# Adaptive-LayerNorm block with windowed and routed attention, squared-ReLU MLP and spiking output

A Trainium2 kernel in raw Bass, and a series of changes to it. Each change is traced through the code, then its result is given.

The kernel walks eight batches, each in 24 attention slots: 16 windowed ("light") and 8 routed ("heavy"). Every engine runs its own unrolled instruction stream, and counting semaphores are what order the streams. For each step pe writes `ps_scores`, dve takes the row minimum, act writes the exponentials to one of five `probs` buffers and normalizes them, pe transposes them in `turn`, act copies them to `probsT`, pe multiplies by the values in `attend`, and dve's `copy_out` sums the result out of PSUM. The steps are skewed, so each slot holds stages of several neighbouring steps. Unit tables such as `SLOT_UNITS` place the projection and MLP matmuls among the slots; most units alternate between two PSUM banks guarded by `filled` and `drained`, while pool and sp handle row scaling, scattering and transfers.

## The inputs

The reference program's inputs, by name, type and shape:

~~~text
L0_attn_x: float32 [8, 512, 256]
L0_attn_gamma_h: float32 [256]
L0_attn_wq_h: float32 [256, 512]
L0_attn_wkv_h: float32 [256, 1024]
L0_attn_wo_h: float32 [512, 256]
L0_attn_ln_g: float32 [256]
L0_attn_ln_b: float32 [256]
L0_attn_wqkv_l: float32 [256, 1536]
L0_attn_wo_l: float32 [512, 256]
L0_attn_rt_q: float32 [256]
L0_attn_rt_kv: float32 [256]
L0_ffn_W_fc: float32 [1024, 256]
L0_ffn_W_proj: float32 [256, 1024]
L0_c: float32 [8, 256]
L0_wmod: float32 [256, 1536]
~~~

## The kernel

This version passes the check below. Parts that the changes do not touch are left out, as marked.

~~~python
from contextlib import ExitStack
import numpy as np
import concourse.bass as bass
from concourse import mybir
F32 = mybir.dt.float32
F32R = mybir.dt.float32r
BF16 = mybir.dt.bfloat16
I32 = mybir.dt.int32
ALU = mybir.AluOpType
ACT = mybir.ActivationFunctionType
AX = mybir.AxisListType
P = 128
B, N, D = 8, 512, 256
H, DH = 8, 64
INNER = H * DH
W = 64
SEL = 256
F = 4 * D
STEPS = 5
T = N // P
KD = D // P
PAIRS = H // 2
NW = N // W
FT = F // P
WF_HIGH = 3 * KD
LOW_PARTS = 3 * KD + 1
LIGHT = PAIRS * T
HEAVY = PAIRS * (SEL // P)
SLOTS = LIGHT + HEAVY
SCALE = DH ** -0.5
BANKS = 2
SLOT_UNITS = {
    0: [("HT", 0), ("K", 1), ("HT", 1)],
    1: [("V", 3), ("HO", 0)],
    2: [("HO", 1)],
    3: [("Q", 2)],
    4: [("K", 2), ("LO", 3)],
    5: [("Q", 3)],
    6: [("K", 3)],
    7: [("HV", 1)],
    8: [("HV", 0)],
    9: [("Z3", 0), ("Z3", 1), ("HQ", 0)],
    10: [("HK", 0), ("FC", 0)],
    11: [("FC", 1), ("SR", 0)],
    12: [("FC", 2), ("YA", 0)],
    13: [("FC", 3), ("YA", 1)],
    14: [("FC", 4), ("YA", 2), ("RK", 0), ("SR", 1)],
    15: [("FC", 5), ("YA", 3)],
    16: [("HQ", 1), ("FC", 6), ("YA", 4)],
    17: [("HK", 1), ("FC", 7), ("YA", 5)],
    18: [("YA", 6), ("ZT", 0), ("ZT", 1), ("RK", 1)],
    19: [("YA", 7), ("NQ", 0)],
    20: [("NK", 0), ("NV", 0)],
    21: [("LO", 0), ("NV", 1)],
    22: [("LO", 1), ("NQ", 1)],
    23: [("LO", 2), ("NV", 2)],
}
LAST_ORDER = [*range(LIGHT // 2), *range(LIGHT, SLOTS)] + [p * T + m for m in range(T) for p in (2, 3)]
LAST_UNITS = {
    0: [("HT", 0), ("K", 1), ("HT", 1)],
    1: [("V", 3), ("HO", 0), ("HO", 1)],
    2: [("HQ", 0)],
    3: [("HK", 0), ("LO", 3)],
    4: [("HV", 1)],
    5: [("HQ", 1)],
    6: [("HK", 1)],
    7: [("HV", 0)],
    8: [("Z3", 0), ("Z3", 1)],
    9: [("FC", 0), ("Q", 2)],
    10: [("FC", 1), ("K", 2)],
    11: [("FC", 2), ("YA", 0)],
    12: [("FC", 3), ("YA", 1)],
    13: [("Q", 3), ("FC", 4), ("YA", 2)],
    14: [("K", 3)],
    15: [("FC", 5), ("YA", 3)],
    16: [("FC", 6), ("YA", 4)],
    17: [("FC", 7), ("YA", 5)],
    18: [("HX", 0), ("HX", 1)],
    19: [("YA", 6), ("YA", 7)],
    20: [("LX", 0)],
    22: [("LX", 1)],
}
FIRST_UNITS = {8: [("WF", 0)], 9: [("WF", 1)], 10: [("WF", 2)], 11: [("WF", 3), ("WP", 0)], 12: [("WP", 1)],
               13: [("WP", 2), ("WP", 3)]}
FIRST_WEIGHTS = [u for units in FIRST_UNITS.values() for u in units]
EARLIER_UNITS = [(k, i) for k in ("HO", "Z3", "FC", "YA") for i in range(FT)] + [("LO", T - 1)]
PROJECTED_AHEAD = [("NQ", 1), ("NV", 0), ("NV", 1), ("NV", 2)]
def slot_units(slot, first, last):
    if last:
        return LAST_UNITS.get(slot, [])
    units = [u for u in SLOT_UNITS[slot] if not (first and u in EARLIER_UNITS)]
    return units + FIRST_UNITS.get(slot, []) if first else units
def slot_at(position, last):
    return LAST_ORDER[position] if last and 0 <= position < SLOTS else position % SLOTS
def iteration_units(first, last):
    return [u for s in range(SLOTS) for u in slot_units(s, first, last)]
SEGMENTS = {
# ... lines 98 to 108 left out
BANKED = {s: [u for u in units if u[0] != "YA"] for s, units in SEGMENTS.items()}
USES = {s: [len(u[k::BANKS]) for k in range(BANKS)] for s, u in BANKED.items()}
# ... lines 111 to 127 left out
THRESHOLDS = spike_thresholds()
# ... lines 129 to 138 left out
def chunk_tokens(segment, i):
    if segment == "tail":
        half, f = divmod(i, FT)
        return f, slice(half * N // 2, (half + 1) * N // 2)
    return i, slice(0, N)
def norm_tokens(segment, i):
    half, k = divmod(i, KD)
    tiles = half_tiles(half if segment == "tail" else None)
    return k, tiles, slice(tiles.start * P, tiles.stop * P)
def half_tiles(half):
    return range(T) if half is None else range(half * T // 2, (half + 1) * T // 2)
def score_columns(s, part):
    if s >= LIGHT:
        return 0, SEL
    m = s % T
    return (W if m == 0 and part == 0 else 0), (2 * W if m == T - 1 and part == 1 else 3 * W)
def probs_columns(s, part):
    lo, hi = score_columns(s, part)
    first = part * SEL if s >= LIGHT else (1 - part) * 3 * W
    return slice(first + lo, first + hi)
def probs_buffer(n):
    return n % (T + 1)
def adaln_block_kernel(nc, x, gamma_h, wq_h, wkv_h, wo_h, ln_g, ln_b, wqkv_l, wo_l, rt_q, rt_kv,
                       w_fc, w_proj, c, wmod, out):
    with ExitStack() as ctx:
        def sb(name, shape, dt=F32):
            return ctx.enter_context(nc.sbuf_tensor(name, shape, dt))
        def sem(name):
            return ctx.enter_context(nc.semaphore(name))
        mod_rows = nc.dram_tensor("mod_rows", [B, 4 * D], F32, kind="Internal").ap()
        sorted_rows = [nc.dram_tensor(f"sorted_rows{r}", [N, D], F32, kind="Internal").ap() for r in range(2)]
        routed_out = nc.dram_tensor("routed_out", [N, D], F32, kind="Internal").ap()
        ident = sb("ident", [P, P])
        ones_bf = sb("ones_bf", [P, 2], BF16)
        later = sb("later", [P, P], BF16)
# ... lines 174 to 239 left out
        raw_wqkv = [hid[:, :, :].rearrange("p t n -> p (t n)"),
                    probs[:, 0:3, :].rearrange("p a n -> p (a n)")]
        raw_wq = loT[:, 2:4, :]
        raw_wkv = [hid[:, 0:2, :].rearrange("p t n -> p (t n)"), v_r[:, :, :].rearrange("p t n -> p (t n)")]
        raw_wfc = [x2[:, :, :], spikes[:, :, :].rearrange("p a n -> p (a n)").rearrange("p (t d) -> p t d", t=T)]
        raw_wproj = [membrane[:, :, :].rearrange("p a n -> p (a n)"), lx[:, :, :].rearrange("p a n -> p (a n)")]
        silu = hn[0:B, 0:3, :]
        siluT = sb("siluT", [P, KD, B])
        silu_first = h1[:, 0, :].rearrange("p (k n) -> p k n", k=KD)
        mod_norm, mod_gate, gates, gates_abs = (v[0:B, i, :] for i in range(4))
        gates_sign = probsT[0:B, :]
        ps_scores = ctx.enter_context(nc.psum_tensor("ps_scores", [P, 2, 512], F32))
        ps_turned = ctx.enter_context(nc.psum_tensor("ps_turned", [P, 2, 512], F32))
        ps_pT = ps_turned[:, :, 0:SEL]
        ps_oT = ps_turned[:, :, SEL:SEL + P]
        ps_y = [ctx.enter_context(nc.psum_tensor(f"ps_y{i}", [P, 512], F32)) for i in range(2)]
        ps_unit = [ctx.enter_context(nc.psum_tensor(f"ps_unit{i}", [P, 512], F32)) for i in range(BANKS)]
        filled = [sem(f"filled{i}") for i in range(BANKS)]
        drained = [sem(f"drained{i}") for i in range(BANKS)]
        consts_made = sem("consts_made")
        zeros_made = sem("zeros_made")
        zero_rows_stored = sem("zero_rows_stored")
        x_loaded = sem("x_loaded")
        mod_a_loaded = sem("mod_a_loaded")
# ... lines 264 to 268 left out
        wr_loaded = sem("wr_loaded")
        wmlp_loaded = sem("wmlp_loaded")
        wo_loaded = sem("wo_loaded")
        exp_c = sem("exp_c")
# ... lines 273 to 333 left out
        def wait_drained(eng, segment, b, *units):
            last = {}
            for u in sorted(units, key=BANKED[segment].index):
                bank, before = bank_use(segment, b, u)
                last[bank] = before + 1
            for bank, count in last.items():
                eng.wait_ge(drained[bank], count)
        def mlp_weight(part, unit):
            kind, i = unit
            if kind == "WF":
                return wfcT[part][:, i // 2, (i % 2) * 512:(i % 2 + 1) * 512]
            return wprojT[part][:, 2 * i:2 * i + 2, :].rearrange("p a n -> p (a n)")
        def low_made_of(segment, b, i):
            if segment != "tail":
                return hid_low, FT * (b - 1) + i + 1
            return (tail_low, i // 2 + 1) if i % 2 else (hid_low, FT * (B - 1) + i // 2 + 1)
        def h2T(segment):
            return hT_whole if segment == "last" else xT
        def light_batch(segment, b, u):
            if u[0] == "LX":
                return B - 1
            return b - 1 if u == ("LO", T - 1) else b
        def x2_rows(n):
            return x2_last if n == B - 1 else x2
        def square_low(eng, segment, b, i):
# ... lines 359 to 362 left out
            if segment == "tail" and i % 2 == 0:
                square = hid_square[:, 0:N // 2]
            wait_drained(eng, segment, b, ("FC", i))
            if segment == "tail" and i == 1:
                eng.wait_ge(hid_low, FT * (B - 1))
# ... lines 368 to 383 left out
        def seal_waits(eng):
            eng.sem_inc(waits_passed, 1)
        block = ctx.enter_context(nc.Block())
        @block.sync
        def _(sp):
            sp.dma_start(silu[:, 0, :], c).then_inc(c_loaded, 16)
            def load_wmod(columns, loaded):
                for k in range(KD):
                    sp.dma_start(raw_wmod[k][:, columns], wmod[k * P:(k + 1) * P, columns]).then_inc(loaded, 16)
# ... lines 393 to 399 left out
            sp.dma_start(raw_wkv[1], wkv_h[P:2 * P, :]).then_inc(wr_loaded, 16)
            sp.wait_ge(zeros_made, 1)
            sp.dma_start(routed_out[0:SEL, :].rearrange("(p r) d -> p (r d)", p=P),
                         probs[:, T, :]).then_inc(zero_rows_stored, 16)
            sp.dma_start(wo_light[:, :, :], wo_l.rearrange("(t p) n -> p t n", p=P)).then_inc(wo_loaded, 16)
            sp.dma_start(wo_heavy[:, :, :], wo_h.rearrange("(t p) n -> p t n", p=P)).then_inc(wo_loaded, 16)
            for i in range(2):
                sp.dma_start(raw_wfc[i],
                             w_fc[i * 512:(i + 1) * 512, :].rearrange("(t p) d -> p t d", p=P)
                             ).then_inc(wmlp_loaded, 16)
                sp.dma_start(raw_wproj[i], w_proj[i * P:(i + 1) * P, :]).then_inc(wmlp_loaded, 16)
            wait_drained(sp, "setup", 0, ("MR", 2))
            sp.dma_start(raw_wq, wq_h.rearrange("(k p) n -> p k n", p=P)).then_inc(wr_loaded, 16)
            sp.wait_ge(low_made, KD)
            sp.dma_start(raw_wkv[0], wkv_h[0:P, :]).then_inc(wr_loaded, 16)
            sp.wait_ge(mod_ready, 1)
            sp.dma_start(mod_rows[:, 0:2 * D], mod_norm).then_inc(mod_stored, 16)
            sp.dma_start(mod_rows[:, 2 * D:4 * D], mod_gate).then_inc(mod_stored, 16)
            sp.wait_ge(mod_stored, 32)
            def mod_row(n, first, last):
                row = mod_rows[n:n + 1, first * D:last * D] if isinstance(n, int) else \
                    mod_rows[bass.ds(n, 1), first * D:last * D]
                return row.rearrange("a n -> (a n)").partition_broadcast(P)
            def batch(t, n):
                a = t[n:n + 1] if isinstance(n, int) else t[bass.ds(n, 1)]
                return a.rearrange("a (t p) d -> p (a t) d", p=P)
            def load_sorted(segment, n):
# ... lines 427 to 433 left out
            def store(n, half):
                sp.wait_ge(final_ready, 2 * n + half + 2)
                sp.dma_start(batch(out, n)[:, 2 * half:2 * half + 2, :],
                             spikes[:, half, :].rearrange("p (t d) -> p t d", t=2)).then_inc(out_stored, 16)
            def store_ho(segment, b, kind="HO"):
                for t in range(2):
                    wait_drained(sp, segment, b, (kind, t))
                    seal_waits(sp)
                sp.dma_start(routed_out[N - SEL:N, :].rearrange("(t p) d -> p t d", p=P),
                             ho).then_inc(ho_stored, 16)
            def iteration(segment, b, first=False, last=False):
                if not last:
                    sp.wait_ge(xT_high, 2 * b + 2)
                    sp.dma_start(xa[:, :, :], batch(x, b + 1)).then_inc(x_loaded, 16)
                    sp.wait_ge(xT_low, 2 * b + 2)
                    sp.dma_start(mod_a[:, :, :].rearrange("p a d -> p (a d)"),
                                 mod_row(b + 1, 0, 2)).then_inc(mod_a_loaded, 16)
                if not first:
                    sp.wait_ge(final_ready, 2 * b - 1)
                    sp.dma_start(gate_b[:, :], mod_row(b - 1, 3, 4)).then_inc(gate_b_loaded, 16)
                    store_ho(segment, b)
                    wait_drained(sp, segment, b, ("LO", 3))
                sp.dma_start(gate_a[:, :], mod_row(b, 2, 3)).then_inc(gate_a_loaded, 16)
                if not first:
                    sp.wait_ge(x2_ready, b)
                else:
                    wait_drained(sp, segment, b, ("WP", 3))
                sp.dma_start(lx[:, :, :], batch(x, b)).then_inc(lx_loaded, 16)
                if not last:
                    load_sorted(segment, b + 1)
                if last:
                    store_ho(segment, b, "HX")
                if not first:
                    store(b - 1, 0)
                    store(b - 1, 1)
# ... lines 469 to 479 left out
        def _(pool):
            pool.memset(ident[:, :], 0.0).then_inc(consts_made, 1)
            pool.memset(later[:, :], 1.0).then_inc(consts_made, 1)
            pool.memset(ones_bf[:, :], 1.0).then_inc(consts_made, 1)
# ... lines 484 to 489 left out
            pool.memset(veps[:, :, :], 1.0).then_inc(final_ready, 1)
            pool.memset(probs[:, T - 1:T + 1, :], 0.0).then_inc(zeros_made, 1)
            pool.wait_ge(consts_made, 6)
            pool.wait_ge(final_ready, 1)
            def rstd_of(i, chain, count, tiles=range(T)):
                ts = slice(tiles.start, tiles.stop)
                pool.tensor_scalar(veps[:, i, ts], mv[:, i, ts, 1], 1e-5, 1.0, ALU.add, ALU.mult).then_inc(chain, 1)
                pool.wait_ge(chain, count)
                return pool.tensor_tensor(rstd[:, i, ts], veps[:, i, ts], neg_half[:, ts], ALU.pow)
            def rstd1(n):
                pool.wait_ge(mv1_ready, n + 1)
                seal_waits(pool)
                rstd_of(0, pool_chain, 5 * n + 1).then_inc(rstd1_ready, 1)
            def rstd2(n):
                pool.wait_ge(mv2_ready, n + 1)
                seal_waits(pool)
                rstd_of(1, pool_chain, 5 * n + 2).then_inc(rstd2_ready, 1)
                pool.tensor_tensor(musq[:, :], mv[:, 1, :, 0], mv[:, 1, :, 0], ALU.mult).then_inc(pool_chain, 1)
                pool.wait_ge(pool_chain, 5 * n + 3)
                pool.tensor_tensor(musq[:, :], musq[:, :], mv[:, 1, :, 1], ALU.add).then_inc(pool_chain, 1)
                pool.wait_ge(pool_chain, 5 * n + 4)
                seal_waits(pool)
                pool.tensor_scalar(veps[:, 3, :], musq[:, :], float(D), 1e-24, ALU.mult, ALU.max).then_inc(pool_chain, 1)
                pool.wait_ge(pool_chain, 5 * n + 5)
                pool.tensor_tensor(rstd[:, 3, :], veps[:, 3, :], neg_half[:, :], ALU.pow).then_inc(norm_ready, 1)
            def norm_rows(segment, n):
                pool.wait_ge(h1_ready, n + 1)
                if segment == "loop":
                    wait_drained(pool, segment, n - 1, ("Z3", 1))
                pool.wait_ge(norm_ready, n + 1)
                seal_waits(pool)
                for t in range(T):
                    ins = pool.tensor_scalar(hn[:, t, :], h1[:, t, :], rstd[:, 3, t:t + 1], 1.0, ALU.mult, ALU.mult)
                ins.then_inc(hn_ready, 1)
            def scatter(segment, n, r, t):
                if t == 0:
                    wait_drained(pool, segment, n - 1, ("RK", r))
                    pool.wait_ge(hn_ready, n + 1)
                    if not (isinstance(n, int) and n == 0):
# ... lines 529 to 551 left out
            def rstd3(n, half=None):
                count = n + 1 + (half or 0)
                pool.wait_ge(mv3_ready, count)
                seal_waits(pool)
                rstd_of(2, pool_chain3, count, half_tiles(half)).then_inc(rstd3_ready, 1)
            def low_part(segment, b, k):
                wait_drained(pool, segment, b, ("ZT", k))
                pool.wait_ge(xT_high, 2 * b + k + 3)
                pool.tensor_tensor(xT[1][:, k, :], full[:, k, :], xT[0][:, k, :].bitcast(F32),
                                   ALU.subtract).then_inc(xT_low, 1)
            def add_x(segment, b, u):
# ... lines 563 to 566 left out
                wait_drained(pool, segment, b, u)
                pool.tensor_tensor(lx[:, t, :], lx[:, t, :], rows, ALU.add).then_inc(lx_ready, 1)
            def unit(segment, b, u):
                kind, i = u
                if kind == "FC":
                    if segment != "tail" or i % 2 == 0:
                        square_low(pool, segment, b, i)
                elif kind == "ZT":
                    low_part(segment, b, i)
                elif kind in ("LO", "LX"):
                    add_x(segment, b, u)
            def iteration(segment, b, first=False, last=False):
                for s in range(SLOTS):
                    for u in slot_units(s, first, last):
                        unit(segment, b, u)
                    if not last and s == 3:
                        rstd1(b + 1)
                    if not first:
                        if s == 3:
                            gather(b - 1, last)
                        if s == (6 if last else 7):
                            rstd3(b - 1)
                        if last and s == 19:
                            gather(b, True, in_tail=True)
                        if s == 23:
                            final(pool, b - 1, 0)
                    if s == 3:
                        save_rank(b)
                    if not last:
                        if s == 10:
                            rstd2(b + 1)
                        if s == 11:
                            norm_rows(segment, b + 1)
                        if 15 <= s < 15 + T:
                            scatter(segment, b + 1, 0, s - 15)
                        if 18 <= s < 18 + T:
                            scatter(segment, b + 1, 1, s - 18)
                if not first:
                    final(pool, b - 1, 1)
            rstd1(0)
            rstd2(0)
            norm_rows("start", 0)
            pool.wait_ge(low_made, KD)
            pool.memset(probs[:, 0, :], 0.0).then_inc(zeros_made, 1)
            for k in range(KD):
                low_part("start", -1, k)
            for r in range(2):
                for t in range(T):
                    scatter("start", 0, r, t)
            iteration("first", 0, first=True)
            for b in range(1, B - 1):
                iteration("loop", b)
            iteration("last", B - 1, last=True)
# ... lines 620 to 628 left out
        def _(act):
# ... lines 630 to 637 left out
            def drain(segment, b, unit):
                bank, before = bank_use(segment, b, unit)
                act.wait_ge(filled[bank], before + 1)
                return ps_unit[bank], drained[bank]
# ... lines 642 to 647 left out
            def unit(segment, b, u):
# ... lines 649 to 693 left out
                elif kind == "FC":
# ... lines 695 to 698 left out
                    elif segment in ("last", "tail"):
                        act.wait_ge(hid_low, n - 1)
                    _, cols = chunk_tokens(segment, i)
                    act.activation(hid_relu[:, i % 2, cols], ps[:, cols], ACT.Relu).then_inc(free, 1)
                    wait_drained(act, segment, b, u)
                    if i >= 2 or segment == "tail" or segment == "last":
                        act.wait_ge(hid_used, n - 1)
                    act.activation(hid_parts[0][:, i % 2, cols], hid_relu[:, i % 2, cols],
                                   ACT.Square).then_inc(hid_high, 1)
            def routed_weights(k):
                act.wait_ge(wr_loaded, 48)
                act.activation(wq_r[0][:, k, :], raw_wq[:, k, :], ACT.Copy).then_inc(high_made, 1)
                act.activation(wkv_r[0][:, k, :], raw_wkv[k], ACT.Copy).then_inc(high_made, 1)
            def exp_step(n, s):
                act.wait_ge(min_ready, n + 1)
                if isinstance(n, int) and n == 0:
                    act.wait_ge(zero_rows_stored, 16)
                    act.wait_ge(zeros_made, 2)
                for part in range(2):
                    lo, hi = score_columns(s, part)
                    ins = act.activation(probs[:, probs_buffer(n), probs_columns(s, part)],
                                         ps_scores[:, part, lo:hi], ACT.Exp,
                                         bias=row_min[:, n % 3, part:part + 1], scale=-1.0,
                                         accum_out=row_sum[:, n % 3, part:part + 1])
                ins.then_inc(exp_ready, 1)
            def normalize(n, s):
                act.wait_ge(inv_ready, n + 1)
                for part in range(2):
                    rows = probs[:, probs_buffer(n), probs_columns(s, part)]
                    ins = act.activation(rows, rows, ACT.Identity, scale=row_inv[:, n % 3, part:part + 1])
                ins.then_inc(probs_ready, 1)
            def copy_pT(n, s):
                act.wait_ge(pT_ready, n + 1)
                if not (isinstance(n, int) and n == 0):
                    act.wait_ge(oT_ready, n)
                if s < LIGHT:
                    act.activation(probsT[:, 0:6 * W].rearrange("p (i c n) -> p c i n", i=3, c=2),
                                   ps_pT[:, :, 0:3 * W].rearrange("p c (i n) -> p c i n", i=3),
                                   ACT.Copy).then_inc(pT_copied, 1)
                else:
                    act.activation(probsT[:, :].rearrange("p (c n) -> p c n", c=2), ps_pT,
                                   ACT.Copy).then_inc(pT_copied, 1)
            def iteration(segment, b, first=False, last=False):
                for s in range(SLOTS):
                    n = SLOTS * b + s
                    if first and s in (1, 2):
                        routed_weights(s - 1)
                    if not (first and s == 0):
                        copy_pT(n - 1, slot_at(s - 1, last))
                    if not (last and s + 2 >= SLOTS):
                        exp_step(n + 2, slot_at(s + 2, last))
                    for u in slot_units(s, first, last):
                        unit(segment, b, u)
                    if not (last and s + 1 >= SLOTS):
                        normalize(n + 1, slot_at(s + 1, last))
# ... lines 754 to 766 left out
        def _(pe):
# ... lines 768 to 779 left out
            def unit(segment, b, u):
# ... lines 781 to 784 left out
                if segment == "first" and u in (("HV", 0), ("HV", 1)):
                    pe.wait_ge(low_made, LOW_PARTS)
                if segment == "first" and u == ("WF", 0):
                    pe.wait_ge(wmlp_loaded, 64)
                ps, full_bank = fill(segment, b, u)
                if kind in ("Q", "K", "NQ", "NK"):
# ... lines 791 to 820 left out
                elif kind in ("LO", "LX"):
                    slots = SLOTS * light_batch(segment, b, u)
                    pe.wait_ge(oT_copied, slots + (LAST_ORDER.index(LIGHT - T + i) + 1 if kind == "LX" else LIGHT))
                    for p in range(PAIRS):
                        ins = pe.matmul(ps[:, 0:D], loT[:, p, i * P:(i + 1) * P], wo_light[:, p, :],
                                        start=(p == 0), stop=(p == PAIRS - 1))
                elif kind in ("HO", "HX"):
                    pe.wait_ge(oT_copied, SLOTS * b if kind == "HO" else SLOTS * b + LAST_ORDER.index(SLOTS - 1) + 1)
                    for p in range(PAIRS):
                        ins = pe.matmul(ps[:, 0:D], hoT[:, p, i * P:(i + 1) * P], wo_heavy[:, p, :],
# ... lines 831 to 887 left out
            def scores(segment, b, n, s):
                if n > 0:
                    pe.wait_ge(exp_ready, n)
                heads = [slice(h * DH, (h + 1) * DH) for h in range(2)]
                if s < LIGHT:
# ... lines 893 to 899 left out
                    for h, c in ((0, 0), (1, 1), (1, 0), (0, 1)):
                        w = h ^ c
                        lo, hi = score_columns(s, w)
                        first_key, query = m * P + (w - 1) * W, m * P + w * W
                        ins = pe.matmul(ps_scores[c * W:(c + 1) * W, w, lo:hi],
                                        qT[heads[h], p % 2, query:query + W],
                                        kT[heads[h], p % 2, first_key + lo:first_key + hi], start=True, stop=True)
                else:
                    p, j = divmod(s - LIGHT, SEL // P)
                    if j == 0 and p % 2 == 0:
                        wait_drained(pe, segment, b, ("HQ", p // 2), ("HK", p // 2))
                    for h, c in ((0, 0), (1, 1), (1, 0), (0, 1)):
                        query = j * P + c * W
                        ins = pe.matmul(ps_scores[c * W:(c + 1) * W, h ^ c, 0:SEL],
                                        qT_r[heads[h], p, query:query + W], kT_r[heads[h], p, :],
                                        start=True, stop=True)
                ins.then_inc(scores_ready, 1)
            def turn(n, s):
                pe.wait_ge(probs_ready, n + 1)
                if n > 0:
                    pe.wait_ge(pT_copied, n)
                if n > 1:
                    pe.wait_ge(oT_copied, n - 1)
                for i in range(3 if s < LIGHT else 4):
                    for c in range(2):
                        run = (i - 1) % 3 if s < LIGHT else i ^ 2 * c
                        rows = slice(c * W, (c + 1) * W)
                        ins = pe.transpose(ps_pT[:, c, i * W:(i + 1) * W],
                                           probs[rows, probs_buffer(n), run * P:(run + 1) * P], ident[rows, rows])
                ins.then_inc(pT_ready, 1)
            def attend(segment, b, n, s):
                pe.wait_ge(pT_copied, n + 1)
                if n > 0:
                    pe.wait_ge(oT_copied, n)
                halves = [slice(i * W, (i + 1) * W) for i in range(2)]
                if s < LIGHT:
                    p, m = divmod(s, T)
                    if p == 0 and m == 2:
                        wait_drained(pe, segment, b, ("V", 3))
                    turned = probsT[:, 0:6 * W].rearrange("p (i c n) -> p i c n", i=3, c=2)
                    cols = [slice(p * P + h * DH, p * P + (h + 1) * DH) for h in range(2)]
                    for g, h in ((0, 0), (1, 1), (1, 0), (0, 1)):
                        both = probsT[halves[g], h * W:h * W + 2 * (3 - 2 * h) * W].rearrange(
                            "p (w n) -> p w n", w=2)[:, :, 0:W]
                        ins = pe.matmul(ps_oT[halves[h], g, :], v[halves[g], m, cols[h]], both,
                                        start=True, stop=m == (T - 1, 0)[g])
                    for g, h in ((0, 0), (1, 1), (1, 0), (0, 1)):
                        if m != (T - 1, 0)[g]:
                            w = 1 - g
                            ins = pe.matmul(ps_oT[halves[h], g, w * W:(w + 1) * W], v[halves[g], m + 1 - 2 * g, cols[h]],
                                            turned[halves[g], 2, h ^ w, :], start=False, stop=True)
                else:
                    p, _ = divmod(s - LIGHT, SEL // P)
                    if s == LIGHT:
                        wait_drained(pe, segment, b, ("HV", 0), ("HV", 1))
                    turned = probsT[:, :].rearrange("p (c i n) -> p i c n", c=2, i=4)
                    cols = [slice(p * P + h * DH, p * P + (h + 1) * DH) for h in range(2)]
                    for t in range(2):
                        for g, h in ((0, 0), (1, 1), (1, 0), (0, 1)):
                            ins = pe.matmul(ps_oT[halves[h], g, :], v_r[halves[g], t, cols[h]],
                                            turned[halves[g], 2 * h + t, :, :], start=(t == 0), stop=(t == 1))
                ins.then_inc(oT_ready, 1)
            def iteration(segment, b, first=False, last=False):
                for s in range(SLOTS):
                    n = SLOTS * b + s
                    if not (last and s + 2 >= SLOTS):
                        scores(segment, b, n + 2, slot_at(s + 2, last))
                    for u in slot_units(s, first, last):
                        unit(segment, b, u)
                    turn(n, slot_at(s, last))
                    if not (first and s == 0):
                        attend(segment, b, n - 1, slot_at(s - 1, last))
                if not last:
                    wait_drained(pe, segment, b, *PROJECTED_AHEAD)
            pe.wait_ge(consts_made, 6)
# ... lines 975 to 998 left out
            for u in SEGMENTS["start"]:
                if u == ("NQ", 0):
                    pe.wait_ge(low_made, KD)
                    pe.wait_ge(wo_loaded, 32)
                unit("start", -1, u)
# ... lines 1004 to 1016 left out
        def _(dve):
            def drain(segment, b, unit):
                bank, before = bank_use(segment, b, unit)
                dve.wait_ge(filled[bank], before + 1)
                return ps_unit[bank], drained[bank]
# ... lines 1022 to 1078 left out
            def compare(segment, n, r, tiles=range(T)):
                if tiles.start == 0:
                    wait_drained(dve, segment, n - 1, ("SR", r))
                    if r == 1:
                        wait_drained(dve, segment, n - 1, ("RK", 0))
                    dve.wait_ge(score_ready, 2 * n + r + 1)
                for j in tiles:
# ... lines 1086 to 1094 left out
            def high_part(segment, b, unit):
# ... lines 1096 to 1098 left out
                wait_drained(dve, segment, b, unit)
                dve.tensor_copy(parts[0][:, k, cols], full[:, k, cols]).then_inc(highs, 1)
                if kind == "Z3":
                    dve.wait_ge(highs, KD * n + i + 1)
# ... lines 1103 to 1152 left out
            def minimum(n, s):
                dve.wait_ge(scores_ready, n + 1)
                (lo, hi), other = score_columns(s, 0), score_columns(s, 1)
                if (lo, hi) == other:
                    ins = dve.tensor_reduce(row_min[:, n % 3, :], ps_scores[:, :, lo:hi], AX.X, ALU.min)
                else:
                    dve.tensor_reduce(row_min[:, n % 3, 0:1], ps_scores[:, 0, lo:hi], AX.X, ALU.min)
                    lo, hi = other
                    ins = dve.tensor_reduce(row_min[:, n % 3, 1:2], ps_scores[:, 1, lo:hi], AX.X,
                                            ALU.min)
                ins.then_inc(min_ready, 1)
            def invert(n, s):
                dve.wait_ge(exp_ready, n + 1)
                dve.reciprocal(row_inv[:, n % 3, :], row_sum[:, n % 3, :]).then_inc(inv_ready, 1)
            def copy_out(n, s):
                dve.wait_ge(oT_ready, n + 1)
                dve.wait_ge(pT_copied, min(n + 2, SLOTS * B))
                dst, (p, m) = (loT, divmod(s, T)) if s < LIGHT else (hoT, divmod(s - LIGHT, SEL // P))
                dve.tensor_reduce(dst[:, p, m * P:(m + 1) * P], ps_oT.rearrange("p g n -> p n g"), AX.X,
                                  ALU.add).then_inc(oT_copied, 1)
            def unit(segment, b, u):
                kind, i = u
                if kind in ("WF", "WP"):
                    ps, free = drain(segment, b, u)
                    dve.wait_ge(high_made, WF_HIGH + FIRST_WEIGHTS.index(u) + 1)
                    dve.tensor_tensor(mlp_weight(1, u), ps[:, :], mlp_weight(0, u).bitcast(F32),
                                      ALU.subtract).then_inc(free, 1)
                elif kind in ("V", "NV", "HV"):
                    if segment == "start":
                        dve.wait_ge(mod_stored, 32)
                    ps, free = drain(segment, b, u)
                    dve.tensor_copy(v_r[:, i, :] if kind == "HV" else v[:, i, :], ps[:, :]).then_inc(free, 1)
                elif kind == "HT":
                    ps, free = drain(segment, b, u)
                    dve.wait_ge(hT_high, 2 * b + i + 1)
                    for k in range(KD):
                        ins = dve.scalar_tensor_tensor(
                            out=hT[1][:, i, k, :], in0=ps[:, k * SEL:(k + 1) * SEL], scalar=gamma_cols[:, 1, k:k + 1],
                            in1=hT[0][:, i, k, :].bitcast(F32), op0=ALU.mult, op1=ALU.subtract)
                    ins.then_inc(free, 1)
                elif kind == "RK":
                    ps, free = drain(segment, b, u)
                    if segment != "start":
                        dve.wait_ge(rank_saved, b + 1)
                    dve.tensor_copy(rank[:, i, :], ps[:, 0:T]).then_inc(free, 1)
                elif kind in ("LO", "LX"):
                    ps, free = drain(segment, b, u)
                    n = light_batch(segment, b, u)
                    dve.wait_ge(gate_a_loaded, 16 * n + 16)
                    if kind == "LO" and i >= 2:
                        dve.wait_ge(lx_ready, T * n + i - 1)
                    rows = lg_last[:, i, :] if kind == "LX" else lg[:, i % 2, :]
                    dve.tensor_tensor(rows, ps[:, 0:D], gate_a[:, :], ALU.mult).then_inc(free, 1)
                elif kind in ("HO", "HX"):
                    ps, free = drain(segment, b, u)
                    if kind == "HX":
                        dve.wait_ge(gate_a_loaded, 16 * b + 16)
                    dve.tensor_tensor(ho[:, i, :], ps[:, 0:D], gate_a[:, :], ALU.mult).then_inc(free, 1)
                elif kind in ("ZT", "Z3"):
                    high_part(segment, b, u)
            def routed_weights(k):
                dve.wait_ge(high_made, KD + 1 + 2 * k)
                dve.tensor_tensor(wq_r[1][:, k, :], raw_wq[:, k, :], wq_r[0][:, k, :].bitcast(F32),
                                  ALU.subtract).then_inc(low_made, 1)
                dve.wait_ge(high_made, KD + 2 + 2 * k)
                dve.tensor_tensor(wkv_r[1][:, k, :], raw_wkv[k], wkv_r[0][:, k, :].bitcast(F32),
                                  ALU.subtract).then_inc(low_made, 1)
            NEURON = {20: [(0, 1), (0, 2)], 21: [(0, 3), (0, 4)], 22: [(0, 5), (1, 1), (1, 2)],
                      23: [(1, 3), (1, 4), (1, 5)]}
            LAST_NEURON = {20: [(0, 1), (0, 2), (0, 3)], 21: [(0, 4), (0, 5), (1, 1)], 22: [(1, 2), (1, 3)],
                           23: [(1, 4), (1, 5)]}
            def stages(segment, b, s, first, last):
                if last:
                    if s == 6:
                        add_rows(b - 1)
                        stats3(b - 1)
                    if s == 7:
                        third_norm(b - 1)
                    for half, step in LAST_NEURON.get(s, []):
                        neuron(b, half, step)
                    return
                if not first:
                    if s == 6:
                        add_rows(b - 1)
                        stats3(b - 1, tiles=range(1))
                    if s == 7:
                        stats3(b - 1, tiles=range(1, T))
                    if s == 8:
                        third_norm(b - 1)
                    for half, step in NEURON.get(s, []):
                        neuron(b, half, step)
                if s == 1:
                    stats1(b + 1, range(2))
                if s == 2:
                    stats1(b + 1, range(2, T))
                if s in (3, 4):
                    center(b + 1, range(2 * (s - 3), 2 * (s - 2)))
                if s == 5:
                    modulate(b + 1)
                if s == 10:
                    stats2(b + 1)
                    router_scores(b + 1, 0)
                if s == 11:
                    router_scores(b + 1, 1)
                if s in (12, 13):
                    compare(segment, b + 1, 0, range(2 * (s - 12), 2 * (s - 11)))
                if s == 14:
                    second_norm(b + 1)
                if s in (15, 16):
                    compare(segment, b + 1, 1, range(2 * (s - 15), 2 * (s - 14)))
            def iteration(segment, b, first=False, last=False):
                for s in range(SLOTS):
                    n = SLOTS * b + s
                    if first and s in (2, 3):
                        routed_weights(s - 2)
                    if not (last and s + 1 >= SLOTS):
                        invert(n + 1, slot_at(s + 1, last))
                    if not (last and s + 2 >= SLOTS):
                        minimum(n + 2, slot_at(s + 2, last))
                    if not (first and s < 2):
                        copy_out(n - 2, slot_at(s - 2, last))
                    for u in slot_units(s, first, last):
                        unit(segment, b, u)
                    stages(segment, b, s, first, last)
            step = [0]
            def link(ins):
                step[0] += 1
                ins.then_inc(setup_chain, 1)
                dve.wait_ge(setup_chain, step[0])
            dve.wait_ge(exp_c, 1)
# ... lines 1283 to 1301 left out
            dve.tensor_copy(shift_b[:, :, :], cols[:, 0:KD, :])
            dve.tensor_scalar(scale_b[:, :, :], cols[:, KD:2 * KD, :], 1.0, None, ALU.add).then_inc(free, 1)
            second_norm(0)
            for k in range(KD):
                dve.wait_ge(high_made, k + 1)
                dve.tensor_tensor(wqkv[1][:, k, :], raw_wqkv[k], wqkv[0][:, k, :].bitcast(F32),
                                  ALU.subtract).then_inc(low_made, 1)
            router_scores(0, 1)
            ps, free = drain("setup", 0, ("MR", 0))
# ... lines 1311 to 1326 left out
            dve.tensor_scalar(gamma_cols[:, 1, :], gamma_cols[:, 0, :], float(D) ** 0.5, None,
                              ALU.mult).then_inc(low_made, 1)
            compare("start", 0, 0)
            unit("start", -1, ("RK", 0))
# ... lines 1331 to 1367 left out
_INS = ["L0_attn_x", "L0_attn_gamma_h", "L0_attn_wq_h", "L0_attn_wkv_h", "L0_attn_wo_h", "L0_attn_ln_g",
        "L0_attn_ln_b", "L0_attn_wqkv_l", "L0_attn_wo_l", "L0_attn_rt_q", "L0_attn_rt_kv", "L0_ffn_W_fc",
        "L0_ffn_W_proj", "L0_c", "L0_wmod"]
def kernel(**inputs):
# ... lines 1372 to 1377 left out
    for name in _INS:
        a = _np.ascontiguousarray(inputs[name])
        arrays[f"in_{name}"] = a
        args.append(nc.dram_tensor(f"in_{name}", a.shape, _mybir.dt.from_np(a.dtype), kind="ExternalInput").ap())
    args.append(nc.dram_tensor("out_x", (B, N, D), F32, kind="ExternalOutput").ap())
# ... lines 1383 to 1385 left out
~~~

## The check

Each version is built for the chip and then run in the instruction-level simulator with its race detector on. The run must end, and the outputs must be finite and agree with the reference within bounds. A version can fail by a data race (a PSUM bank conflict among them), a semaphore race, a deadlock, NaN or inf, wrong values, a read of memory that it has not written, or a refusal by the build. The simulator fills memory that was never written with NaN and refuses most reads of bytes that still belong to an earlier tile.

## Change 1, to the kernel above

~~~diff
--- before.py
+++ after.py
@@ -156,8 +156,8 @@
     lo, hi = score_columns(s, part)
     first = part * SEL if s >= LIGHT else (1 - part) * 3 * W
     return slice(first + lo, first + hi)
-def probs_buffer(n):
-    return n % (T + 1)
+def probs_buffer(s):
+    return s % T if s < LIGHT else (1, 2, T)[(s - LIGHT) % 3]
 def adaln_block_kernel(nc, x, gamma_h, wq_h, wkv_h, wo_h, ln_g, ln_b, wqkv_l, wo_l, rt_q, rt_kv,
                        w_fc, w_proj, c, wmod, out):
     with ExitStack() as ctx:
@@ -249,9 +249,9 @@
         mod_norm, mod_gate, gates, gates_abs = (v[0:B, i, :] for i in range(4))
         gates_sign = probsT[0:B, :]
         ps_scores = ctx.enter_context(nc.psum_tensor("ps_scores", [P, 2, 512], F32))
+        ps_oT = ps_scores[:, :, SEL:SEL + P]
         ps_turned = ctx.enter_context(nc.psum_tensor("ps_turned", [P, 2, 512], F32))
         ps_pT = ps_turned[:, :, 0:SEL]
-        ps_oT = ps_turned[:, :, SEL:SEL + P]
         ps_y = [ctx.enter_context(nc.psum_tensor(f"ps_y{i}", [P, 512], F32)) for i in range(2)]
         ps_unit = [ctx.enter_context(nc.psum_tensor(f"ps_unit{i}", [P, 512], F32)) for i in range(BANKS)]
         filled = [sem(f"filled{i}") for i in range(BANKS)]
@@ -916,10 +916,8 @@
                 ins.then_inc(scores_ready, 1)
             def turn(n, s):
                 pe.wait_ge(probs_ready, n + 1)
-                if n > 0:
+                if not (isinstance(n, int) and n == 0):
                     pe.wait_ge(pT_copied, n)
-                if n > 1:
-                    pe.wait_ge(oT_copied, n - 1)
                 for i in range(3 if s < LIGHT else 4):
                     for c in range(2):
                         run = (i - 1) % 3 if s < LIGHT else i ^ 2 * c
@@ -931,6 +929,7 @@
                 pe.wait_ge(pT_copied, n + 1)
                 if n > 0:
                     pe.wait_ge(oT_copied, n)
+                pe.wait_ge(exp_ready, min(n + 4, SLOTS * B))
                 halves = [slice(i * W, (i + 1) * W) for i in range(2)]
                 if s < LIGHT:
                     p, m = divmod(s, T)
@@ -941,12 +940,12 @@
                     for g, h in ((0, 0), (1, 1), (1, 0), (0, 1)):
                         both = probsT[halves[g], h * W:h * W + 2 * (3 - 2 * h) * W].rearrange(
                             "p (w n) -> p w n", w=2)[:, :, 0:W]
-                        ins = pe.matmul(ps_oT[halves[h], g, :], v[halves[g], m, cols[h]], both,
+                        ins = pe.matmul(ps_oT[halves[h], g ^ h, :], v[halves[g], m, cols[h]], both,
                                         start=True, stop=m == (T - 1, 0)[g])
                     for g, h in ((0, 0), (1, 1), (1, 0), (0, 1)):
                         if m != (T - 1, 0)[g]:
                             w = 1 - g
-                            ins = pe.matmul(ps_oT[halves[h], g, w * W:(w + 1) * W], v[halves[g], m + 1 - 2 * g, cols[h]],
+                            ins = pe.matmul(ps_oT[halves[h], g ^ h, w * W:(w + 1) * W], v[halves[g], m + 1 - 2 * g, cols[h]],
                                             turned[halves[g], 2, h ^ w, :], start=False, stop=True)
                 else:
                     p, _ = divmod(s - LIGHT, SEL // P)
@@ -956,7 +955,7 @@
                     cols = [slice(p * P + h * DH, p * P + (h + 1) * DH) for h in range(2)]
                     for t in range(2):
                         for g, h in ((0, 0), (1, 1), (1, 0), (0, 1)):
-                            ins = pe.matmul(ps_oT[halves[h], g, :], v_r[halves[g], t, cols[h]],
+                            ins = pe.matmul(ps_oT[halves[h], g ^ h, :], v_r[halves[g], t, cols[h]],
                                             turned[halves[g], 2 * h + t, :, :], start=(t == 0), stop=(t == 1))
                 ins.then_inc(oT_ready, 1)
             def iteration(segment, b, first=False, last=False):
@@ -1166,7 +1165,7 @@
                 dve.reciprocal(row_inv[:, n % 3, :], row_sum[:, n % 3, :]).then_inc(inv_ready, 1)
             def copy_out(n, s):
                 dve.wait_ge(oT_ready, n + 1)
-                dve.wait_ge(pT_copied, min(n + 2, SLOTS * B))
+                dve.wait_ge(scores_ready, min(n + 5, SLOTS * B))
                 dst, (p, m) = (loT, divmod(s, T)) if s < LIGHT else (hoT, divmod(s - LIGHT, SEL // P))
                 dve.tensor_reduce(dst[:, p, m * P:(m + 1) * P], ps_oT.rearrange("p g n -> p n g"), AX.X,
                                   ALU.add).then_inc(oT_copied, 1)
@@ -1265,12 +1264,12 @@
                     n = SLOTS * b + s
                     if first and s in (2, 3):
                         routed_weights(s - 2)
+                    if not (first and s < 2):
+                        copy_out(n - 2, slot_at(s - 2, last))
                     if not (last and s + 1 >= SLOTS):
                         invert(n + 1, slot_at(s + 1, last))
                     if not (last and s + 2 >= SLOTS):
                         minimum(n + 2, slot_at(s + 2, last))
-                    if not (first and s < 2):
-                        copy_out(n - 2, slot_at(s - 2, last))
                     for u in slot_units(s, first, last):
                         unit(segment, b, u)
                     stages(segment, b, s, first, last)
~~~

It moves `ps_oT` from the `ps_turned` banks into the `ps_scores` banks, revises the waits of `turn`, `attend` and `copy_out`, and redefines `probs_buffer`. Two things are to be checked: whether the `exp_ready` and `scores_ready` waits keep engines apart in the `ps_scores` banks without a cycle, and whether `probs_buffer`, still called with `n`, returns only buffers that `turn` has finished reading.

Each `ps_scores` bank now holds `scores` in columns 0 to 255 and `ps_oT` in 256 to 383. On pe, `attend` k stands between `scores` k+3 and `scores` k+4. Its wait `pe.wait_ge(exp_ready, min(n + 4, SLOTS * B))` ends `exp_step` k+3, which itself followed `minimum` k+3, and `oT_copied` at k ends `copy_out` k-1.

`copy_out` k waits for `scores_ready` at k+5, so `scores` k+4 has landed, and pe's next write, `attend` k+1, waits for `oT_copied` at k+1. Act's `exp_step` k+4 needs `minimum` k+4, which dve's FIFO runs after `copy_out` k. As for a cycle, dve runs `copy_out` k-1, `invert` k+2 and `minimum` k+3 in that order, and their waits need only `attend` k-1, `scores` k+3 and `exp_step` k+2, none of which waits for `attend` k.

Called with `n`, `probs_buffer` returns n % 4 below 16 and cycles 1, 2, 4 afterwards. The nearest reuse is three steps, as 13 to 16. Act issues `copy_pT` n-3 directly before `exp_step` n, and its `pT_ready` wait at n-2 means `turn` n-3 has ended.

Verdict: it passes the check.

Result: the version passed the check.

## Change 2, on top of change 1

~~~diff
--- before.py
+++ after.py
@@ -40,15 +40,15 @@
     7: [("HV", 1)],
     8: [("HV", 0)],
     9: [("Z3", 0), ("Z3", 1), ("HQ", 0)],
-    10: [("HK", 0), ("FC", 0)],
-    11: [("FC", 1), ("SR", 0)],
-    12: [("FC", 2), ("YA", 0)],
-    13: [("FC", 3), ("YA", 1)],
-    14: [("FC", 4), ("YA", 2), ("RK", 0), ("SR", 1)],
-    15: [("FC", 5), ("YA", 3)],
-    16: [("HQ", 1), ("FC", 6), ("YA", 4)],
-    17: [("HK", 1), ("FC", 7), ("YA", 5)],
-    18: [("YA", 6), ("ZT", 0), ("ZT", 1), ("RK", 1)],
+    10: [("FC", 0), ("FC", 1)],
+    11: [("FC", 2), ("YA", 0), ("SR", 0)],
+    12: [("HK", 0), ("FC", 3)],
+    13: [("FC", 4), ("YA", 1)],
+    14: [("FC", 5), ("YA", 2), ("RK", 0), ("SR", 1)],
+    15: [("FC", 6), ("YA", 3)],
+    16: [("HQ", 1), ("FC", 7)],
+    17: [("HK", 1), ("YA", 4), ("ZT", 0), ("ZT", 1), ("RK", 1)],
+    18: [("YA", 5), ("YA", 6)],
     19: [("YA", 7), ("NQ", 0)],
     20: [("NK", 0), ("NV", 0)],
     21: [("LO", 0), ("NV", 1)],
@@ -156,8 +156,8 @@
     lo, hi = score_columns(s, part)
     first = part * SEL if s >= LIGHT else (1 - part) * 3 * W
     return slice(first + lo, first + hi)
-def probs_buffer(s):
-    return s % T if s < LIGHT else (1, 2, T)[(s - LIGHT) % 3]
+def probs_buffer(n):
+    return n % (T + 1)
 def adaln_block_kernel(nc, x, gamma_h, wq_h, wkv_h, wo_h, ln_g, ln_b, wqkv_l, wo_l, rt_q, rt_kv,
                        w_fc, w_proj, c, wmod, out):
     with ExitStack() as ctx:
~~~

It rearranges slots 10 to 18 of `SLOT_UNITS` and returns `probs_buffer` to `n % (T + 1)`. Two things are to be checked: whether each `FC` unit's `hid_used` wait on act is met by a `YA` unit that pe reaches without needing act's later `normalize`, and whether the `ZT` units write `xT` only after the last `FC` matmul has read it.

On act, `FC` i writes `hid_parts[0][:, i % 2, cols]`, so `act.wait_ge(hid_used, n - 1)` requires `YA` i-2 to have read that half. `FC` 3, 4 and 5 need a `YA` one slot later, which pe reaches before that slot's `turn`. `FC` 6 stands in slot 15 and `YA` 4 in slot 17. The first iteration drops both kinds, so this is met at b = 1, where slot 15 is step 39. By the end of slot 15 pe has issued only `YA` 0 to 3; `FC` 6 needs `YA` 4.

Act's slot order is `copy_pT`, `exp_step`, units, `normalize`, so `normalize` 40 sits behind that wait and `probs_ready` stays at 40. Pe finishes slot 15, issues `HQ` 1 and `FC` 7, and `turn` 40 waits for 41. `YA` 4 is in pe's next slot. Act waits for pe and pe for act.

The `ZT` units follow `FC` 7 on pe, whose matmuls complete in program order (the Trainium skill, "TensorE: Matmul & The Clock Gate"), and `low_part` waits for `ZT` to drain. That order holds, but the circle never opens.

Verdict: it deadlocks.

Result: the version deadlocked.

~~~text
DeadlockException: Deadlock detected!
simulate(): machine quiescent with 9 timeline(s) still parked — deadlock:
  Core 0: PE waits for ACT, ACT waits for PE.
  Core 0: PE is stuck at I-5832 (EventSemaphore, just before kernel.py:925): probs_ready (Sem128) is 40 and must be >= 41. ACT I-2074 (Activation, kernel.py:728) would add 1, but comes 2 instructions after I-2071, where ACT is stuck; 151 more instructions would add to it.
  Core 0: ACT is stuck at I-2071 (Activation, kernel.py:706): hid_used (Sem172) is 4 and must be >= 5. PE I-5881 (Matmult, kernel.py:883) would add 1, but comes 44 instructions after I-5832, where PE is stuck; 67 more instructions would add to it.
[cut]
~~~

## Change 3, to the kernel above

~~~diff
--- before.py
+++ after.py
@@ -407,7 +407,7 @@
                 sp.dma_start(raw_wfc[i],
                              w_fc[i * 512:(i + 1) * 512, :].rearrange("(t p) d -> p t d", p=P)
                              ).then_inc(wmlp_loaded, 16)
-                sp.dma_start(raw_wproj[i], w_proj[i * P:(i + 1) * P, :]).then_inc(wmlp_loaded, 16)
+            sp.dma_start(raw_wproj[1], w_proj[P:2 * P, :]).then_inc(wmlp_loaded, 16)
             wait_drained(sp, "setup", 0, ("MR", 2))
             sp.dma_start(raw_wq, wq_h.rearrange("(k p) n -> p k n", p=P)).then_inc(wr_loaded, 16)
             sp.wait_ge(low_made, KD)
@@ -448,7 +448,10 @@
                     sp.wait_ge(xT_low, 2 * b + 2)
                     sp.dma_start(mod_a[:, :, :].rearrange("p a d -> p (a d)"),
                                  mod_row(b + 1, 0, 2)).then_inc(mod_a_loaded, 16)
-                if not first:
+                if first:
+                    sp.wait_ge(low_made, LOW_PARTS)
+                    sp.dma_start(raw_wproj[0], w_proj[0:P, :]).then_inc(wmlp_loaded, 16)
+                else:
                     sp.wait_ge(final_ready, 2 * b - 1)
                     sp.dma_start(gate_b[:, :], mod_row(b - 1, 3, 4)).then_inc(gate_b_loaded, 16)
                     store_ho(segment, b)
~~~

It moves the load of `raw_wproj[0]` from setup into the first iteration, behind a wait on `low_made` for `LOW_PARTS`. Two things are to be checked: whether `low_made` reaches `LOW_PARTS` without needing any transfer that sp issues after that wait, and whether the `wmlp_loaded` wait still covers all four loads before any unit reads them, with `membrane` otherwise unused meanwhile.

Dve makes the seven `low_made` increments: two for `raw_wqkv`, one for `gamma_cols`, and four in `routed_weights`, at the head of slots 2 and 3. Those need act's `routed_weights` in slots 1 and 2, behind `act.wait_ge(wr_loaded, 48)`, and its three transfers are issued in setup. On sp, `xa` and `mod_a` precede the new wait. Behind it come `raw_wproj[0]`, `gate_a`, `lx` and batch 1's sorted rows. Slots 0 to 2 of the first iteration hold no units but `HT`, `K` 1 and `V` 3 of batch 0, and dve's `stats1` there takes batch 1's rows, which `xa` brings; `gate_a` first serves `LO` 0 in slot 21. Sp therefore passes.

Two `raw_wfc` loads and two `raw_wproj` loads add 16 each, 64 in all, so `pe.wait_ge(wmlp_loaded, 64)` before `WF` 0 in slot 8 still needs every one in full. Pe's `HV` 1 in slot 7 already waits for `low_made` at 7. `membrane` held these same rows from setup until `WP` in slots 11 to 13, so the later load lies inside a span already reserved for them, and `stages` calls `neuron` only when `first` is false.

Verdict: it passes the check.

Result: the version passed the check.

## Change 4, on top of change 1

~~~diff
--- before.py
+++ after.py
@@ -156,8 +156,8 @@
     lo, hi = score_columns(s, part)
     first = part * SEL if s >= LIGHT else (1 - part) * 3 * W
     return slice(first + lo, first + hi)
-def probs_buffer(s):
-    return s % T if s < LIGHT else (1, 2, T)[(s - LIGHT) % 3]
+def probs_buffer(n):
+    return n % (T + 1)
 def adaln_block_kernel(nc, x, gamma_h, wq_h, wkv_h, wo_h, ln_g, ln_b, wqkv_l, wo_l, rt_q, rt_kv,
                        w_fc, w_proj, c, wmod, out):
     with ExitStack() as ctx:
@@ -916,8 +916,10 @@
                 ins.then_inc(scores_ready, 1)
             def turn(n, s):
                 pe.wait_ge(probs_ready, n + 1)
-                if not (isinstance(n, int) and n == 0):
+                if n > 0:
                     pe.wait_ge(pT_copied, n)
+                if n > 1:
+                    pe.wait_ge(oT_copied, n - 1)
                 for i in range(3 if s < LIGHT else 4):
                     for c in range(2):
                         run = (i - 1) % 3 if s < LIGHT else i ^ 2 * c
~~~

It returns `probs_buffer` to `n % (T + 1)` and gives `turn` its wait on `oT_copied` again. Two things are to be checked: whether `copy_out`, with its own `scores_ready` wait, can always reach the count `turn` needs without waiting on that `turn`, and whether `turn` has finished reading a `probs` buffer before `exp_step` writes it again five steps later.

`turn` n stands in pe's slot n and waits for `oT_copied` at n - 1, which `copy_out` n-2 supplies from the head of dve's slot n. That call's `oT_ready` wait needs `attend` n-2, the last work of pe's slot n-1. Its `scores_ready` wait at n + 3 needs `scores` n+2, which opens pe's slot n, ahead of `turn`. `scores` n+2 needs `exp_step` n+1, in act's slot n-1. Before `copy_out`, dve has `invert` n and `minimum` n+1, which need `exp_step` n and `scores` n+1, and units that pe fills in slot n-1. Nothing in this chain asks for `turn` n. Near the end, `min(n + 5, SLOTS * B)` stops at 192, the number of score steps.

With `n % (T + 1)`, steps n and n+5 share a buffer. Act issues `exp_step` n+5 in its slot n+3, directly behind `copy_pT` n+2. That copy waits for `pT_ready` at n + 3, which counts the last transpose of each `turn` through n+2. `turn` n has thus finished reading before the buffer is overwritten.

Verdict: it passes the check.

Result: the version passed the check.
